# Completion signalling of the up-projection in the routed-expert feed-forward stage (ffn1): tensor engine to scalar engine

A Trainium2 kernel in raw Bass, reviewed for correctness before it was run.

## The reference

~~~python
import numpy as np
import jax
import jax.numpy as jnp
def _softmax(x, axis=-1):
    return jax.nn.softmax(x, axis=axis)
def _gelu(x):
    return jax.nn.gelu(x, approximate=True)
def _silu(x):
    return jax.nn.silu(x)
def _sigmoid(x):
    return jax.nn.sigmoid(x)
def _layernorm(x, axis=-1, eps=1e-05):
    m = jnp.mean(x, axis=axis, keepdims=True)
    v = jnp.var(x, axis=axis, keepdims=True)
    return (x - m) / jnp.sqrt(v + eps)
def _scatter_add(tgt, idx, src, axis=0):
    return tgt.at[idx].add(src)
def _segment_sum(src, seg, n):
    return jax.ops.segment_sum(src, seg, n)
kernel_name = 'mk_macaron_d2_jaxref_r8_e40b61'
def setup_inputs(seed: int=0):
    np.random.seed(seed)
    _w = jnp.asarray
    def _L0_attn_setup():
        import jax, jax.numpy as jnp
        import numpy as np
        B, S, D = (4, 512, 128)
        H, HD = (16, 64)
        EPS = 1e-06
        def _feature_map(t):
            return jax.nn.elu(t) + 1.0
        key = jax.random.key(seed)
        ks = jax.random.split(key, 9)
        sd = 1.0 / np.sqrt(D)
        x = jax.random.normal(ks[0], (B, S, D), dtype=jnp.float32)
        wq = jax.random.normal(ks[1], (D, H, HD), dtype=jnp.float32) * sd
        bq = jnp.zeros((H, HD), dtype=jnp.float32)
        wk = jax.random.normal(ks[2], (D, H, HD), dtype=jnp.float32) * sd
        bk = jnp.zeros((H, HD), dtype=jnp.float32)
        wv = jax.random.normal(ks[3], (D, H, HD), dtype=jnp.float32) * sd
        bv = jnp.zeros((H, HD), dtype=jnp.float32)
        wo = jax.random.normal(ks[4], (H, HD, D), dtype=jnp.float32) * (1.0 / np.sqrt(H * HD))
        bo = jnp.zeros((D,), dtype=jnp.float32)
        return {'x': x, 'wq': wq, 'bq': bq, 'wk': wk, 'bk': bk, 'wv': wv, 'bv': bv, 'wo': wo, 'bo': bo}
    _L0_attn_in = _L0_attn_setup()
    def _L0_ffn_setup():
        import jax, jax.numpy as jnp
        import numpy as np
        D = 128
        H = 16
        DH = D // H
        DC = D // 4
        HID = 256
        G = 2
        EPG = 4
        E = G * EPG
        TOPK = 2
        EPS = 1e-06
        B, T = (2, 256)
        def _rope_sincos(t, dh):
            inv_freq = 1.0 / 10000.0 ** (jnp.arange(0, dh, 2, dtype=jnp.float32) / dh)
            ang = jnp.arange(t, dtype=jnp.float32)[:, None] * inv_freq[None, :]
            return (jnp.sin(ang), jnp.cos(ang))
        def _apply_rope(x, sin, cos):
            x1 = x[..., ::2]
            x2 = x[..., 1::2]
            r = jnp.stack([x1 * cos - x2 * sin, x1 * sin + x2 * cos], axis=-1)
            return r.reshape(x.shape)
        def _swiglu(x):
            a, b = jnp.split(x, 2, axis=-1)
            return jax.nn.silu(a) * b
        def _rmsnorm(x, w):
            return x * jax.lax.rsqrt(jnp.mean(x * x, axis=-1, keepdims=True) + EPS) * w
        key = jax.random.key(seed)
        ks = jax.random.split(key, 14)
        s = 0.02
        return {'src': jax.random.normal(ks[0], (B, T, D), jnp.float32), 'Wq': jax.random.normal(ks[1], (D, D), jnp.float32) * s, 'Wk_c': jax.random.normal(ks[2], (D, DC), jnp.float32) * s, 'Wv_c': jax.random.normal(ks[3], (D, DC), jnp.float32) * s, 'Wk': jax.random.normal(ks[4], (DC, D), jnp.float32) * s, 'Wv': jax.random.normal(ks[5], (DC, D), jnp.float32) * s, 'Wo': jax.random.normal(ks[6], (D, D), jnp.float32) * s, 'W_shared_in': jax.random.normal(ks[7], (D, 2 * HID), jnp.float32) * s, 'W_shared_out': jax.random.normal(ks[8], (HID, D), jnp.float32) * s, 'W1_shared': jax.random.normal(ks[9], (D, 2 * HID), jnp.float32) * s, 'W2_experts': jax.random.normal(ks[10], (E, HID, D), jnp.float32) * s, 'Wg_gate': jax.random.normal(ks[11], (D, G), jnp.float32) * s, 'We_gate': jax.random.normal(ks[12], (D, E), jnp.float32) * s, 'group_bias': jnp.zeros((G,), jnp.float32), 'expert_bias': jnp.zeros((E,), jnp.float32), 'norm1_w': jnp.ones((D,), jnp.float32), 'norm2_w': jnp.ones((D,), jnp.float32)}
    _L0_ffn_in = _L0_ffn_setup()
    def _L1_attn_setup():
        import jax, jax.numpy as jnp
        import numpy as np
        HIDDEN = 128
        NUM_HEADS = 16
        HEAD_SIZE = 64
        key = jax.random.key(seed)
        ks = jax.random.split(key, 5)
        B, S = (2, 256)
        scale = 1.0 / np.sqrt(HIDDEN)
        x = jax.random.normal(ks[0], (B, S, HIDDEN), dtype=jnp.float32)
        W_qkv = jax.random.normal(ks[1], (HIDDEN, 3 * NUM_HEADS * HEAD_SIZE), dtype=jnp.float32) * scale
        b_qkv = jnp.zeros((3 * NUM_HEADS * HEAD_SIZE,), dtype=jnp.float32)
        W_out = jax.random.normal(ks[2], (NUM_HEADS * HEAD_SIZE, HIDDEN), dtype=jnp.float32) * scale
        b_out = jnp.zeros((HIDDEN,), dtype=jnp.float32)
        return {'x': x, 'W_qkv': W_qkv, 'b_qkv': b_qkv, 'W_out': W_out, 'b_out': b_out}
    _L1_attn_in = _L1_attn_setup()
    def _L1_ffn_setup():
        import jax, jax.numpy as jnp
        import numpy as np
        B, S, D, E, F = (2, 128, 128, 14, 256)
        key = jax.random.key(seed)
        k0, k1, k2, k3 = jax.random.split(key, 4)
        h = jax.random.normal(k0, (B, S, D), jnp.float32)
        gate_w = jax.random.normal(k1, (E, D), jnp.float32) * 0.02
        w1 = jax.random.normal(k2, (E, D, F), jnp.float32) * (1.0 / np.sqrt(D).astype(np.float32))
        b1 = jnp.zeros((E, F), jnp.float32)
        w2 = jax.random.normal(k3, (E, F, D), jnp.float32) * (1.0 / np.sqrt(F).astype(np.float32))
        b2 = jnp.zeros((E, D), jnp.float32)
        return {'h': h, 'gate_w': gate_w, 'w1': w1, 'b1': b1, 'w2': w2, 'b2': b2}
    _L1_ffn_in = _L1_ffn_setup()
    _d = {'L0_attn_x': _L0_attn_in['x'], 'L0_attn_wq': _L0_attn_in['wq'], 'L0_attn_bq': _L0_attn_in['bq'], 'L0_attn_wk': _L0_attn_in['wk'], 'L0_attn_bk': _L0_attn_in['bk'], 'L0_attn_wv': _L0_attn_in['wv'], 'L0_attn_bv': _L0_attn_in['bv'], 'L0_attn_wo': _L0_attn_in['wo'], 'L0_attn_bo': _L0_attn_in['bo'], 'L0_ffn_Wq': _L0_ffn_in['Wq'], 'L0_ffn_Wk_c': _L0_ffn_in['Wk_c'], 'L0_ffn_Wv_c': _L0_ffn_in['Wv_c'], 'L0_ffn_Wk': _L0_ffn_in['Wk'], 'L0_ffn_Wv': _L0_ffn_in['Wv'], 'L0_ffn_Wo': _L0_ffn_in['Wo'], 'L0_ffn_W_shared_in': _L0_ffn_in['W_shared_in'], 'L0_ffn_W_shared_out': _L0_ffn_in['W_shared_out'], 'L0_ffn_W1_shared': _L0_ffn_in['W1_shared'], 'L0_ffn_W2_experts': _L0_ffn_in['W2_experts'], 'L0_ffn_Wg_gate': _L0_ffn_in['Wg_gate'], 'L0_ffn_We_gate': _L0_ffn_in['We_gate'], 'L0_ffn_group_bias': _L0_ffn_in['group_bias'], 'L0_ffn_expert_bias': _L0_ffn_in['expert_bias'], 'L0_ffn_norm1_w': _L0_ffn_in['norm1_w'], 'L0_ffn_norm2_w': _L0_ffn_in['norm2_w'], 'L1_attn_W_qkv': _L1_attn_in['W_qkv'], 'L1_attn_b_qkv': _L1_attn_in['b_qkv'], 'L1_attn_W_out': _L1_attn_in['W_out'], 'L1_attn_b_out': _L1_attn_in['b_out'], 'L1_ffn_gate_w': _L1_ffn_in['gate_w'], 'L1_ffn_w1': _L1_ffn_in['w1'], 'L1_ffn_b1': _L1_ffn_in['b1'], 'L1_ffn_w2': _L1_ffn_in['w2'], 'L1_ffn_b2': _L1_ffn_in['b2']}
    _x0 = _d['L0_attn_x']
    _d['L0_attn_x'] = jax.random.normal(jax.random.fold_in(jax.random.key(seed), 1), (4, 1024, 128), dtype=_x0.dtype)
    del _x0
    return _d
def reference(L0_attn_x, L0_attn_wq, L0_attn_bq, L0_attn_wk, L0_attn_bk, L0_attn_wv, L0_attn_bv, L0_attn_wo, L0_attn_bo, L0_ffn_Wq, L0_ffn_Wk_c, L0_ffn_Wv_c, L0_ffn_Wk, L0_ffn_Wv, L0_ffn_Wo, L0_ffn_W_shared_in, L0_ffn_W_shared_out, L0_ffn_W1_shared, L0_ffn_W2_experts, L0_ffn_Wg_gate, L0_ffn_We_gate, L0_ffn_group_bias, L0_ffn_expert_bias, L0_ffn_norm1_w, L0_ffn_norm2_w, L1_attn_W_qkv, L1_attn_b_qkv, L1_attn_W_out, L1_attn_b_out, L1_ffn_gate_w, L1_ffn_w1, L1_ffn_b1, L1_ffn_w2, L1_ffn_b2):
    def _L0_attn_ref(x, wq, bq, wk, bk, wv, bv, wo, bo):
        import jax, jax.numpy as jnp
        import numpy as np
        B, S, D = (4, 512, 128)
        H, HD = (16, 64)
        EPS = 1e-06
        def _feature_map(t):
            return jax.nn.elu(t) + 1.0
        q = jnp.einsum('nsf,fhd->nshd', x, wq) + bq
        k = jnp.einsum('nsf,fhd->nshd', x, wk) + bk
        v = jnp.einsum('nsf,fhd->nshd', x, wv) + bv
        qm = _feature_map(q)
        km = _feature_map(k)
        kv = jnp.einsum('nshd,nshm->nhmd', km, v)
        z = 1.0 / (jnp.einsum('nlhd,nhd->nlh', qm, jnp.sum(km, axis=1)) + EPS)
        y = jnp.einsum('nlhd,nhmd,nlh->nlhm', qm, kv, z)
        out = jnp.einsum('nlhm,hmf->nlf', y, wo) + bo
        return out
    def _L0_ffn_ref(src, Wq, Wk_c, Wv_c, Wk, Wv, Wo, W_shared_in, W_shared_out, W1_shared, W2_experts, Wg_gate, We_gate, group_bias, expert_bias, norm1_w, norm2_w):
        import jax, jax.numpy as jnp
        import numpy as np
        D = 128
        H = 16
        DH = D // H
        DC = D // 4
        HID = 256
        G = 2
        EPG = 4
        E = G * EPG
        TOPK = 2
        EPS = 1e-06
        B, T = (2, 256)
        def _rope_sincos(t, dh):
            inv_freq = 1.0 / 10000.0 ** (jnp.arange(0, dh, 2, dtype=jnp.float32) / dh)
            ang = jnp.arange(t, dtype=jnp.float32)[:, None] * inv_freq[None, :]
            return (jnp.sin(ang), jnp.cos(ang))
        def _apply_rope(x, sin, cos):
            x1 = x[..., ::2]
            x2 = x[..., 1::2]
            r = jnp.stack([x1 * cos - x2 * sin, x1 * sin + x2 * cos], axis=-1)
            return r.reshape(x.shape)
        def _swiglu(x):
            a, b = jnp.split(x, 2, axis=-1)
            return jax.nn.silu(a) * b
        def _rmsnorm(x, w):
            return x * jax.lax.rsqrt(jnp.mean(x * x, axis=-1, keepdims=True) + EPS) * w
        Bb, Tt, C = src.shape
        q = (src @ Wq).reshape(Bb, Tt, H, DH).transpose(0, 2, 1, 3)
        k = (src @ Wk_c @ Wk).reshape(Bb, Tt, H, DH).transpose(0, 2, 1, 3)
        v = (src @ Wv_c @ Wv).reshape(Bb, Tt, H, DH).transpose(0, 2, 1, 3)
        sin, cos = _rope_sincos(Tt, DH)
        q = _apply_rope(q, sin, cos)
        k = _apply_rope(k, sin, cos)
        attn = jnp.einsum('bhqd,bhkd->bhqk', q, k) / np.sqrt(DH).astype(np.float32)
        attn = jax.nn.softmax(attn, axis=-1)
        sa = jnp.einsum('bhqk,bhkd->bhqd', attn, v)
        sa = sa.transpose(0, 2, 1, 3).reshape(Bb, Tt, C) @ Wo
        x = _rmsnorm(src + sa, norm1_w)
        S = Bb * Tt
        flat = x.reshape(S, C)
        shared = _swiglu(flat @ W_shared_in) @ W_shared_out
        g_probs = jax.nn.softmax(flat @ Wg_gate + group_bias, -1)
        g_idx = jnp.argmax(g_probs, axis=-1)
        e_logits = flat @ We_gate + expert_bias
        e_group = jnp.arange(E) // EPG
        in_group = e_group[None, :] == g_idx[:, None]
        e_probs = jax.nn.softmax(jnp.where(in_group, e_logits, -jnp.inf), -1)
        g_prob = jnp.take_along_axis(g_probs, g_idx[:, None], axis=1)
        p_expert = e_probs * g_prob
        topv, topi = jax.lax.top_k(p_expert, TOPK)
        w = jnp.zeros((S, E), flat.dtype).at[jnp.arange(S)[:, None], topi].set(topv)
        h = _swiglu(flat @ W1_shared)
        routed = jnp.zeros_like(shared)
        for e in range(E):
            routed = routed + h @ W2_experts[e] * w[:, e:e + 1]
        out = x + (shared + routed).reshape(Bb, Tt, C)
        return _rmsnorm(out, norm2_w)
    def _L1_attn_ref(x, W_qkv, b_qkv, W_out, b_out):
        import jax, jax.numpy as jnp
        import numpy as np
        HIDDEN = 128
        NUM_HEADS = 16
        HEAD_SIZE = 64
        B, S, _ = x.shape
        qkv = x @ W_qkv + b_qkv
        qkv = qkv.reshape(B, S, 3 * NUM_HEADS, HEAD_SIZE)
        Q = qkv[:, :, :NUM_HEADS, :]
        K = qkv[:, :, NUM_HEADS:2 * NUM_HEADS, :]
        V = qkv[:, :, 2 * NUM_HEADS:, :]
        scores = jnp.einsum('bqhi,bkhi->bhqk', Q, K) / jnp.sqrt(jnp.float32(HEAD_SIZE))
        mask = jnp.triu(jnp.full((S, S), -10000.0, dtype=scores.dtype), k=1)
        scores = scores + mask
        probs = jax.nn.softmax(scores, axis=-1)
        vals = jnp.einsum('bkhi,bhqk->bqhi', V, probs)
        vals = vals.reshape(B, S, NUM_HEADS * HEAD_SIZE)
        return vals @ W_out + b_out
    def _L1_ffn_ref(h, gate_w, w1, b1, w2, b2):
        import jax, jax.numpy as jnp
        import numpy as np
        B, S, D, E, F = (2, 128, 128, 14, 256)
        Bb, Ss, Dd = h.shape
        x = h.reshape(Bb * Ss, Dd)
        logits = x @ gate_w.T
        probs = jax.nn.softmax(logits, axis=-1)
        top2_p, top2_i = jax.lax.top_k(probs, 2)
        w = top2_p / jnp.maximum(top2_p.sum(-1, keepdims=True), 1e-10)
        hh = jnp.einsum('nd,edf->nef', x, w1) + b1
        hh = jax.nn.gelu(hh, approximate=False)
        all_out = jnp.einsum('nef,efd->ned', hh, w2) + b2
        n = jnp.arange(x.shape[0])
        out0 = all_out[n, top2_i[:, 0]]
        out1 = all_out[n, top2_i[:, 1]]
        moe_out = w[:, 0:1] * out0 + w[:, 1:2] * out1
        result = jnp.clip(x + moe_out, -100.0, 100.0).reshape(Bb, Ss, Dd)
        return result
    x = L0_attn_x
    x = x + 0.5 * _L0_ffn_ref(_layernorm(x, axis=-1), L0_ffn_Wq, L0_ffn_Wk_c, L0_ffn_Wv_c, L0_ffn_Wk, L0_ffn_Wv, L0_ffn_Wo, L0_ffn_W_shared_in, L0_ffn_W_shared_out, L0_ffn_W1_shared, L0_ffn_W2_experts, L0_ffn_Wg_gate, L0_ffn_We_gate, L0_ffn_group_bias, L0_ffn_expert_bias, L0_ffn_norm1_w, L0_ffn_norm2_w)
    x = x + _L0_attn_ref(_layernorm(x, axis=-1), L0_attn_wq, L0_attn_bq, L0_attn_wk, L0_attn_bk, L0_attn_wv, L0_attn_bv, L0_attn_wo, L0_attn_bo)
    x = x + 0.5 * _L0_ffn_ref(_layernorm(x, axis=-1), L0_ffn_Wq, L0_ffn_Wk_c, L0_ffn_Wv_c, L0_ffn_Wk, L0_ffn_Wv, L0_ffn_Wo, L0_ffn_W_shared_in, L0_ffn_W_shared_out, L0_ffn_W1_shared, L0_ffn_W2_experts, L0_ffn_Wg_gate, L0_ffn_We_gate, L0_ffn_group_bias, L0_ffn_expert_bias, L0_ffn_norm1_w, L0_ffn_norm2_w)
    x = x + 0.5 * _L1_ffn_ref(_layernorm(x, axis=-1), L1_ffn_gate_w, L1_ffn_w1, L1_ffn_b1, L1_ffn_w2, L1_ffn_b2)
    x = x + _L1_attn_ref(_layernorm(x, axis=-1), L1_attn_W_qkv, L1_attn_b_qkv, L1_attn_W_out, L1_attn_b_out)
    x = x + 0.5 * _L1_ffn_ref(_layernorm(x, axis=-1), L1_ffn_gate_w, L1_ffn_w1, L1_ffn_b1, L1_ffn_w2, L1_ffn_b2)
    return x
_drawn_inputs = setup_inputs
def setup_inputs(seed=0):
    import zlib
    import numpy as np
    out = dict(_drawn_inputs(seed))
    spreads = {'L0_attn_bq': (0.0, 2.0),
     'L0_attn_bk': (0.0, 2.0),
     'L0_attn_bv': (0.0, 0.1),
     'L0_attn_bo': (0.0, 0.1),
     'L0_ffn_group_bias': (0.0, 0.8),
     'L0_ffn_expert_bias': (0.0, 0.8),
     'L0_ffn_norm1_w': (1.0, 0.2),
     'L0_ffn_norm2_w': (1.0, 0.2),
     'L1_attn_b_qkv': (0.0, 0.1),
     'L1_attn_b_out': (0.0, 0.1),
     'L1_ffn_b1': (0.0, 0.409),
     'L1_ffn_b2': (0.0, 0.299)}
    factors = {'L0_attn_wq': 6.91,
     'L0_attn_wk': 4.683,
     'L0_ffn_Wq': 8.0,
     'L0_ffn_Wk_c': 8.0,
     'L0_ffn_Wv_c': 8.0,
     'L0_ffn_Wk': 8.0,
     'L0_ffn_Wv': 8.0,
     'L0_ffn_Wo': 8.0,
     'L0_ffn_W_shared_in': 5.421,
     'L0_ffn_W_shared_out': 5.377,
     'L0_ffn_W1_shared': 8.0,
     'L0_ffn_W2_experts': 8.0,
     'L0_ffn_Wg_gate': 8.0,
     'L0_ffn_We_gate': 8.0}
    for name, (base, spread) in spreads.items():
        noise = np.random.default_rng([zlib.crc32(name.encode()), seed]).standard_normal(out[name].shape)
        drawn = base * np.exp(spread * noise) if base else spread * noise
        out[name] = jnp.asarray(drawn.astype(out[name].dtype))
    for name, factor in factors.items():
        out[name] = (out[name] * factor).astype(out[name].dtype)
    return out
~~~

## The kernel before

This version passed the check below.

Parts that the change does not touch are left out, as marked.

~~~python
from contextlib import ExitStack
from itertools import count
import numpy as np
import concourse.bass as bass
from concourse import mybir
F32 = mybir.dt.float32
BF16 = mybir.dt.bfloat16
ALU = mybir.AluOpType
ACT = mybir.ActivationFunctionType
AX = mybir.AxisListType
P = 128
BATCH, SEQ, D = 4, 1024, 128
TOKENS = BATCH * SEQ
BT = 512
TPB = BT // P
NBLK = TOKENS // BT
NT = TOKENS // P
HALVES = SEQ // BT
H0, DH = 16, 8
GH = 4
NG = H0 // GH
PARTS = 3
STK = PARTS * PARTS * DH
KMAX = STK
KROWS = KMAX + PARTS
VW = 32
KT = SEQ // P
HID, E0, EPG = 256, 8, 4
GA = 2
H1, HD = 16, 64
NP = H1 // 2
E1, F1 = 14, 256
MAXT = 30
assert MAXT >= (2 * SEQ + E1 * (P - 1)) // P
LN_EPS, RMS_EPS, LIN_EPS = 1e-5, 1e-6, 1e-6
LOWEST = -3e38
# ... lines 37 to 49 left out
def build(nc, a, out):
    SEMS.clear()
    FRONT.clear()
    with ExitStack() as ctx:
        X = ctx.enter_context(nc.sbuf_tensor("X", [P, NT + TPB, D], F32))
        XN = ctx.enter_context(nc.sbuf_tensor("XN", [P, NT, D], F32))
        XNT = ctx.enter_context(nc.sbuf_tensor("XNT", [P, TOKENS], F32))
        IDN = ctx.enter_context(nc.sbuf_tensor("IDN", [P, P], F32))
        PS = ctx.enter_context(nc.psum_tensor("PS", [P, 8, BT], F32))
        PW = ctx.enter_context(nc.sbuf_tensor("PW", [P, TPB], F32))
        scratch = dict(
            QQ=nc.dram_tensor("q_parts", [BATCH * H0, PARTS, DH, SEQ], BF16, kind="Internal").ap(),
            KK=nc.dram_tensor("k_parts", [BATCH * H0, DH, PARTS, SEQ], BF16, kind="Internal").ap(),
            V=nc.dram_tensor("v_heads", [BATCH * NG, SEQ, GH * DH], F32, kind="Internal").ap(),
            GT=[nc.dram_tensor(f"expert_tokens{b}", [MAXT * P, D], F32, kind="Internal").ap() for b in range(BATCH)],
            YT=[nc.dram_tensor(f"expert_outputs{b}", [MAXT * P, D], F32, kind="Internal").ap() for b in range(BATCH)],
            Z=nc.dram_tensor("z_sums", [HALVES, 2, BT], F32, kind="Internal").ap(),
            O=nc.dram_tensor("o_heads", [BATCH * NG + 1, P, SEQ], F32, kind="Internal").ap(),
# ... lines 68 to 89 left out
STAGES = count()
SEMS, FRONT = [], []
def stage(nc, ctx, sems=SEMS):
    number = next(STAGES)
    def sb(name, shape, dt=F32):
        return ctx.enter_context(nc.sbuf_tensor(f"{name}_{number}", shape, dt))
    def sem(name):
        sems.append(nc.alloc_semaphore(f"{name}_{number}"))
# ... lines 98 to 103 left out
def start(nc, a, g):
    X, IDN, PW = g["X"], g["IDN"], g["PW"]
# ... lines 106 to 118 left out
class LayerNorm:
    COPIES = NBLK
# ... lines 121 to 195 left out
class Output:
    HELD = 4
# ... lines 198 to 223 left out
def rope(nc, a, g, output, ln):
    with ExitStack() as ctx:
        sb, sem = stage(nc, ctx)
        buffers = dict(
            Q=sb("ra_q", [P, 2, GH, SEQ], BF16),
            K=sb("ra_k", [P, 2, GH, SEQ], BF16),
            QO=sb("ra_qo", [P, 2, GH // 2, SEQ], BF16),
            KO=sb("ra_ko", [P, 2, GH // 2, SEQ], BF16),
            VA=sb("ra_va", [P, 2, KT, GH, VW]),
            PR=sb("ra_p", [P, 2, GH, BT]),
# ... lines 234 to 236 left out
class Projection:
    HELD = 4
# ... lines 239 to 261 left out
    SETS = 3
    def sync(self, sp, first):
# ... lines 264 to 287 left out
        K = self.buffers["K"]
# ... lines 289 to 296 left out
    def tensor(self, pe):
        IDN, PS, XNT = self.g["IDN"], self.g["PS"], self.g["XNT"]
# ... lines 299 to 331 left out
    def gpsimd(self, pool):
# ... lines 333 to 335 left out
        VA = self.buffers["VA"]
# ... lines 337 to 339 left out
    def vector(self, dve, maxima):
        PS, W = self.g["PS"], self.W
# ... lines 342 to 428 left out
def rope_attention(nc, g, buffers, sb, sem, project, output_rows):
    IDN, PS, QQ, KK, V, O = (g[k] for k in ("IDN", "PS", "QQ", "KK", "V", "O"))
    ITERS = BATCH * NG
    STEPS = HALVES * KT
    PH = GH // 2
    TILES = PH * KT * HALVES
    LOADS = PH * 2 + 2
    HD2 = P // 2
    MROWS = 2 * PARTS * DH
    EVEN, ODD = slice(0, MROWS), slice(HD2, HD2 + MROWS)
    LATE = 4
    def pairs_of(uses):
        return [list(uses[i:i + 2]) for i in range(0, len(uses), 2)]
    REST = [(1, c) for c in range(TILES // 2, TILES)]
    FIRST = [(0, c) for c in range(TILES)]
    BEGIN = [(1, c) for c in range(TILES // 2)]
    HALF = pairs_of(REST + FIRST + BEGIN)
    HALF[(TILES // 2 + LATE) // 2 - 1].append(("turn", 1))
    HALF[(TILES // 2 + TILES + LATE) // 2 - 1].append(("turn", 0))
    RING = [use for half in HALF for use in half]
    assert len(HALF) == 2 * STEPS and [len(half) for half in HALF].count(2) == len(HALF) - 2
    assert len(RING) % 3 == 0
    PRO = FIRST + BEGIN[:LATE] + [("turn", 0)] + BEGIN[LATE:]
    LAST = pairs_of(REST) + [[("turn", 1)]]
# ... lines 453 to 459 left out
    Q, K, QO, KO, VA, PR = (buffers[k] for k in ("Q", "K", "QO", "KO", "VA", "PR"))
# ... lines 461 to 479 left out
    TURNED = {use[1]: h // 2 + 1 for h, half in enumerate(HALF) for use in half if use[0] == "turn"}
# ... lines 481 to 733 left out
def ffn0(nc, a, g, output, coming, next_norm):
    X, XN, XNT, IDN, PS, PW = (g[k] for k in ("X", "XN", "XNT", "IDN", "PS", "PW"))
    front = None if next_norm else coming
    ot, s_ot, HELD = output.ot, output.s_ot, output.HELD
    G = GA + E0
    FT = HID // P
    EB = BT // D
    HB = E0 // EB
    UNITS = [(k, f) for k in range(2) for f in range(FT)]
    assert len(UNITS) == TPB
    HT = NT // 2
    SPARE = 3
    STATS, NORMS = {(1, 0): 0, (2, 0): 1}, {(1, 2): 0, (2, 2): 1}
    TURNS = {(1, 3): 0, (2, 3): 1}
    FILL = {(1, 3): ("x", 0), (2, 3): ("x", 1), (3, 0): ("l", 0), (4, 1): ("r", 0)}
    EXPS = (3, 2)
    ROUTED = {(3, 1): (0,), (3, 2): (1,), (3, 3): (2,), (4, 0): (3, 4), (4, 2): (5,), (4, 3): (6, 7), (5, 0): (8,)}
    SENDS = {4: [(0, i) for i in range(KT)], 5: [(0, i) for i in range(KT, 2 * KT)], 6: [(1, i) for i in range(2 * KT)]}
# ... lines 752 to 755 left out
    LAST = NBLK - 2
    with ExitStack() as ctx:
        sb, sem = stage(nc, ctx)
        LG = sb("f0_lg", [P, NT, G])
# ... lines 760 to 776 left out
        W = sb("e0_w", [P, NT, E0])
# ... lines 778 to 800 left out
        s_w, s_o, s_rc, s_sa, s_saT, s_T, s_pr, s_ya, s_ssa, s_msa, s_ra, s_x1, s_x1T, s_xt, s_lt, s_lg = (
            sem("ao_" + n) for n in ("weights", "o_turned", "recip", "normalised", "sa_turned", "saT_ready",
                                     "projected", "y_ready", "squares", "mean", "rms", "x1_ready", "x1_turned",
                                     "xnt_copied", "logits", "logits_read"))
        s_d, s_e, s_c, s_up, s_sg, s_h, s_dn, s_sh, s_ac, s_y, s_ss, s_ms, s_r, s_z, s_n2, s_x = (
            sem("e0_" + n) for n in ("differences", "exps", "chain", "up_done", "silu_done", "hidden", "down_done", "shared_done", "combined",
                                     "y_ready", "squares", "mean", "rms", "z_ready", "norm_halved", "x_added"))
        def banks(n):
            return (6, 7) if n < LAST else (0, 1)
        with nc.Block() as block:
# ... lines 811 to 830 left out
            def _(pe):
# ... lines 832 to 867 left out
                def up(n, i):
# ... lines 869 to 871 left out
                    for c in range(2):
                        mm = pe.matmul(PS[:, 4 + 2 * (i % 2) + c, :], wi[:, k, (FT * c + f) * P:(FT * c + f + 1) * P],
                                       XNT[:, BT * n:BT * (n + 1)], start=True, stop=True)
                    mm.then_inc(s_up, 1)
                for k in range(NBLK + 3):
                    if k < NBLK:
# ... lines 878 to 928 left out
                for n in range(NBLK):
# ... lines 930 to 933 left out
                    for j in range(TPB):
                        if n + 1 < NBLK:
                            up(n + 1, j)
                        for h in range(HB):
                            pe.wait_ge(s_ac, E0 * (TPB * n + j - 1) + EB * (h + 1) if j else E0 * TPB * n)
                            for f in range(FT):
                                mm = pe.matmul(PS[:, h, :], hT[:, u, FT + f, j * P:(j + 1) * P],
                                               w2[:, f, h * EB:(h + 1) * EB, :], start=(f == 0), stop=(f == FT - 1))
                            mm.then_inc(s_dn, 1)
                        shared(n, j)
                        fill(n, j)
            @block.vector
            def _(dve):
# ... lines 947 to 1037 left out
                for n in range(NBLK):
                    u = n % 2
                    ch.wait()
                    for j in range(TPB):
                        if n + 1 < NBLK:
                            if j == 0 and n:
                                dve.wait_ge(s_dn, TPB * HB * n)
                            hidden(n + 1, j)
                        for x in range(E0):
                            if x % EB == 0:
                                dve.wait_ge(s_dn, HB * (TPB * n + j) + x // EB + 1)
                            if x:
                                dve.wait_ge(s_ac, E0 * (TPB * n + j) + x)
# ... lines 1051 to 1100 left out
            def _(act):
# ... lines 1102 to 1124 left out
                def silu(n, i):
                    act.wait_ge(s_up, len(UNITS) * n + i + 1)
                    if n or i >= 2:
                        act.wait_ge(s_h, len(UNITS) * n + i - 1)
# ... lines 1129 to 1172 left out
class LinearWeights:
    def __init__(self, a, room, sb, sem):
        self.a = a
        C = H1 * HD
# ... lines 1177 to 1199 left out
def linear_attention(nc, a, g, ln, next_norm, weights):
    X, XN, XNT, IDN, PS = (g[k] for k in ("X", "XN", "XNT", "IDN", "PS"))
    C = H1 * HD
    CB = C // BT
    PB = BT // P
    RB = 3
    QB = 4
    CHUNKS = 4
    QS = HALVES * NP
    SUMS, MULTIPLY, DENOM = 2, 5, NP + 1
    PREP = {1: 0, 3: 1, 5: 2, 6: 3}
    with ExitStack() as ctx:
# ... lines 1212 to 1217 left out
        M = sb("la_m", [P, 2, NP, D])
        BW = sb("la_bw", [P, NP, D])
# ... lines 1220 to 1223 left out
        AT = sb("la_at", [P, NP, 2, HD])
        ks = sb("la_ks", [P, NP])
        ksm = sb("la_ksm", [P, NP, VW])
        G = sb("la_g", [P, NP, D])
# ... lines 1228 to 1232 left out
        (s_one, s_xb, s_pm, s_pc, s_bw, s_pj, s_rd, s_ex, s_re, s_km, s_at, s_sum, s_ks, s_ksb, s_ksm, s_ate, s_gm, s_g,
         s_q, s_eq, s_qm, s_dn, s_de, s_z, s_sp, s_sc, s_o, s_add) = (sem("la_" + n) for n in (
             "ones", "x_biased", "prepared", "prep_copied", "bias_blocks", "projected", "psum_read", "exp_k", "relu_k",
             "k_ready", "gathered", "k_summed", "ksum_done", "ksum_copied", "ksum_rows", "gather_copied", "g_done", "g_ready",
# ... lines 1237 to 1240 left out
        with nc.Block() as block:
# ... lines 1242 to 1251 left out
            def _(pe):
# ... lines 1253 to 1313 left out
                def denominators(b, c):
# ... lines 1315 to 1321 left out
                    for p in range(NP):
                        r = 32 * (p % PB)
                        mm = pe.matmul(PS[r:r + VW, 7, :], ksm[:, p, :], qm[:, c, p, :], start=(p < PB), stop=(p >= PB))
                    mm.then_inc(s_dn, 1)
                def spread(b, c, half):
                    n = HALVES * b + c
# ... lines 1328 to 1443 left out
            def _(dve):
# ... lines 1445 to 1448 left out
                def denominators(b, c):
                    n = HALVES * b + c
                    dve.wait_ge(s_dn, n + 1)
                    dve.wait_ge(s_z, CHUNKS * n)
                    dve.tensor_scalar(de[:, :], PS[:, 7, :], LIN_EPS, None, ALU.add).then_inc(s_de, 1)
# ... lines 1454 to 1471 left out
                for b in range(BATCH):
# ... lines 1473 to 1484 left out
                    for k in range(QS):
# ... lines 1486 to 1492 left out
                        if k + 1 == SUMS:
# ... lines 1494 to 1497 left out
                            if b:
                                dve.wait_ge(s_dn, HALVES * b)
                            dve.tensor_tensor(ksm[:, :, :], rows[:, :, :], bc(ks[:, :], [[1, NP], [0, VW]]),
                                              ALU.mult).then_inc(s_ksm, 1)
# ... lines 1502 to 1527 left out
class Front:
    def __init__(self, a, g, sb, sem):
        self.a, self.g = a, g
        FT = F1 // P
# ... lines 1532 to 1596 left out
    PARTS = 9
# ... lines 1598 to 1699 left out
                           bc(self.sel[:, b, j, :], [[0, KT - j], [1, E1]]), start=False, stop=(j == KT - 1), skip_group_check=True)
        mm.then_inc(signal, 1)
    def prepare(self, act):
        act.wait_ge(self.s_g, 16 * 4)
        act.activation(self.trib[:, :, :], self.tri[:, :, :], ACT.Copy).then_inc(self.s_tri, 1)
    def copy(self, act, m, bank, filled):
        act.wait_ge(*filled)
        act.activation(self.g["XNT"][:, BT * m:BT * (m + 1)], self.g["PS"][:, bank, :], ACT.Copy).then_inc(self.s_copied, 1)
    def read_logits(self, act, b, bank, filled):
        act.wait_ge(*filled)
        if b:
            act.wait_ge(self.s_d, b)
        act.activation(self.lg[:, :, :].rearrange("p n e -> p (n e)"), self.g["PS"][:, bank, 0:KT * E1], ACT.Copy).then_inc(self.s_lread, 1)
    def exps(self, act, b):
        act.wait_ge(self.s_d, b + 1)
        act.activation(self.p[:, :, :], self.p[:, :, :], ACT.Exp).then_inc(self.s_e, 1)
    def read_ranks(self, act, b, bank, filled):
        act.wait_ge(*filled)
        if b:
            act.wait_ge(self.s_slot, b)
        act.activation(self.rk[:, :, :].rearrange("p n e -> p (n e)"), self.g["PS"][:, bank, 0:self.SEL], ACT.Copy).then_inc(self.s_rread, 1)
    def read(self, kind, i):
        return {"x": (self.s_copied, i + 1), "l": (self.s_lread, i + 1), "r": (self.s_rread, i + 1)}[kind]
def ffn1(nc, a, g, front, BEGIN, filled, out=None, next_norm=None):
    X, XN, XNT, IDN, PS, GT, YT = (g[k] for k in ("X", "XN", "XNT", "IDN", "PS", "GT", "YT"))
    FT = F1 // P
    B1, B2 = front.B1, front.B2
    TILES = BATCH * MAXT
    PAIRS = TILES // 2
    CHUNKS = [4] * 7 + [2]
    NC = len(CHUNKS)
    assert sum(CHUNKS) == MAXT
    HEADS = [MAXT * b + sum(CHUNKS[:c]) for b in range(BATCH) for c in range(NC)]
    SIZES = CHUNKS * BATCH
    CHUNK = [c for c, size in enumerate(SIZES) for _ in range(size)]
    UB, YB, WB, YR = 3, 2, 8, 4
    AHEAD = 2
    SPARE = 7
    assert BATCH == 4
    FILL, READ, EXPS, NORM, PART = {"x": (4, 6), "l": (8,), "r": (16,)}, {"x": (5, 7), "l": (10,), "r": (18,)}, 12, 2, (
        10, 12, 13, 14, 15, 18, 19, 20, 21)
    USES = sorted((BEGIN[b] + at, b, kind, i) for b in BEGIN for kind, ats in FILL.items() for i, at in enumerate(ats)
                  if BEGIN[b] + at >= 0)
    RATE, BURST, LANDING = 1.6, 1, 2.5
    def ready(what, b):
        if what == "send":
            return BEGIN[b] + PART[-1] + 1 if b in BEGIN else 0
        return MAXT // 2 * (b + 1) + 1
    PLAN, COMBINE, at = [], {}, 0.0
    todo = {}
    for step in range(2 * KT * 6):
        if step < 2 * KT:
            what, b = "send", 2
        elif todo.get(("send", 3), 0) < 2 * KT and (at >= ready("send", 3) or todo.get(("fetch", 0), 0) == 2 * KT):
            what, b = "send", 3
        else:
            what, b = "fetch", min(b for b in range(BATCH) if todo.get(("fetch", b), 0) < 2 * KT)
        i = todo.get((what, b), 0)
        todo[what, b] = i + 1
        at = max(at, ready(what, b))
        PLAN.append((what, b, i, min(int(at if step % BURST == 0 else PLAN[-1][3]), PAIRS)))
        if what == "fetch" and i % 2 and b < BATCH - 1:
            COMBINE[int(2 * (at + LANDING))] = (b, i // 2)
        at += 1 / RATE
    assert len(COMBINE) == (BATCH - 1) * KT and len(set(PLAN)) == 2 * KT * 6
    LOADS = {3: (0,), 4: (1, 2), 5: (3, 4), 6: (5, 6, 7)}
    TURN = {HEADS[c] // 2 - 3: c for c in range(2, len(HEADS))}
    with ExitStack() as ctx:
        sb, sem = stage(nc, ctx)
        g["USES"].append("f1")
        wall, b2, wt, slot, te = front.wall, front.b2, front.wt, front.slot, front.te
        xg = sb("f1_xg", [P, NC, TPB, D])
        xT = sb("f1_xT", [P, 2, BT])
        wb = sb("f1_wb", [P, WB, B2])
        hh = sb("f1_hh", [P, UB, 2, FT, P])
        yb = sb("f1_yb", [P, YR, TPB, D])
        yk = sb("f1_yk", [P, 2, KT, 2, D])
        acc = sb("f1_acc", [P, KT, D])
        (s_tr, s_xt, s_wc, s_up, s_h, s_dn, s_ev, s_ac, s_cl, s_ad) = (sem("f1_" + n) for n in (
            "x_turned", "x_copied", "w_copied", "up_done", "hidden", "down_done", "y_ready", "combined", "clipped", "x_added"))
        s_out = sem("f1_result_stored")
        s_xg = [sem(f"f1_x_loaded{c}") for c in range(NC)]
        s_ys = [sem(f"f1_y_stored{r}") for r in range(YR)]
        s_yk = [[sem(f"f1_y_back{u}_{j}") for j in range(KT)] for u in range(2)]
        with nc.Block() as block:
            @block.sync
            def _(sp):
                def rows(tensors, c):
                    b = c // NC
                    first = HEADS[c] - MAXT * b
                    return tensors[b][P * first:P * (first + SIZES[c]), :].rearrange("(t p) d -> p t d", p=P)
                def load(c):
                    b, k = divmod(c, NC)
                    sp.wait_ge(front.s_sc[b], 16 * 2 * KT)
                    if b:
                        sp.wait_ge(s_tr, c - NC + 1)
                    sp.dma_start(xg[:, k, 0:SIZES[c], :], rows(GT, c)).then_inc(s_xg[k], 16)
                def store(c):
                    sp.wait_ge(s_ev, HEADS[c] + SIZES[c])
                    sp.dma_start(rows(YT, c), yb[:, c % YR, 0:SIZES[c], :]).then_inc(s_ys[c % YR], 16)
                def result(b):
                    if out is not None:
                        sp.wait_ge(s_ad, HALVES * (b + 1))
                        sp.dma_start(out[b].rearrange("(t p) d -> p t d", p=P), X[:, KT * b:KT * (b + 1), :]).then_inc(s_out, 16)
                for c in range(NC):
                    load(c)
                for b in range(BATCH):
                    for k in range(NC):
                        store(NC * b + k)
                        if b + 1 < BATCH:
                            for k2 in LOADS.get(k, ()):
                                load(NC * (b + 1) + k2)
                    if b >= 2:
                        result(b - 2)
                result(BATCH - 2)
                result(BATCH - 1)
                for r in range(YR):
                    sp.wait_ge(s_ys[r], 16 * NC * BATCH // YR)
                if out is not None:
                    sp.wait_ge(s_out, 16 * BATCH)
            @block.tensor
            def _(pe):
                def routing(k):
                    for at, (pair, b, kind, i) in enumerate(USES):
                        if pair == k:
                            if at:
                                _, b0, kind0, i0 = USES[at - 1]
                                pe.wait_ge(*front.read(kind0, HALVES * b0 + i0 if kind0 == "x" else b0))
                            if kind == "x":
                                front.turn(pe, HALVES * b + i, SPARE, front.s_turned)
                            elif kind == "l":
                                front.logits(pe, b, SPARE, front.s_l)
                            else:
                                front.ranks(pe, b, SPARE, front.s_rk)
                def turn(c):
                    b, k = divmod(c, NC)
                    pe.wait_ge(s_xg[k], 16 * (b + 1))
                    if c >= 2:
                        pe.wait_ge(s_xt, c - 1)
                    for j in range(SIZES[c]):
                        mm = pe.transpose(PS[:, c % 2, j * P:(j + 1) * P], xg[:, k, j, :], IDN[:, :])
                    mm.then_inc(s_tr, 1)
                def up(k):
                    if k >= UB:
                        pe.wait_ge(s_h, k - UB + 1)
                    for t in range(2):
                        i = 2 * k + t
                        c = CHUNK[i]
                        j = i - HEADS[c]
                        pe.wait_ge(s_xt, c + 1)
                        pe.wait_ge(s_wc, i + 1)
                        for f in range(FT):
                            mm = pe.matmul(PS[:, 2 + k % UB, (FT * t + f) * P:(FT * t + f + 1) * P],
                                           wb[:, i % WB, f * P:(f + 1) * P], xT[:, c % 2, j * P:(j + 1) * P],
                                           start=True, stop=True)
                    mm.then_inc(s_up, 1)
                def down(k):
                    pe.wait_ge(s_h, k + 1)
                    if k >= YB:
                        pe.wait_ge(s_ev, 2 * (k - YB + 1))
                    for t in range(2):
                        for f in range(FT):
                            mm = pe.matmul(PS[:, 5 + k % YB, t * D:(t + 1) * D], hh[:, k % UB, t, f, :],
                                           wb[:, (2 * k + t) % WB, F1 + f * P:F1 + (f + 1) * P],
                                           start=(f == 0), stop=(f == FT - 1))
                    mm.then_inc(s_dn, 1)
                turn(0)
                turn(1)
                for k in range(AHEAD):
                    up(k)
                for k in range(PAIRS):
                    if k in TURN:
                        turn(TURN[k])
                    if k + AHEAD < PAIRS:
                        up(k + AHEAD)
                    down(k)
                    routing(k)
                if next_norm:
                    for n in range(next_norm.done):
                        if n:
                            pe.wait_ge(next_norm.copied, n)
                        else:
                            pe.wait_ge(*front.read("r", BATCH - 1))
                        next_norm.turn(pe, n, SPARE)
            @block.scalar
            def _(act):
                def routing(k):
                    for b, first in BEGIN.items():
                        if k - first in READ["x"]:
                            m = HALVES * b + READ["x"].index(k - first)
                            front.copy(act, m, SPARE, (front.s_turned, m + 1 - filled["x"]))
                        elif k - first in READ["l"]:
                            front.read_logits(act, b, SPARE, (front.s_l, b + 1 - filled["l"]))
                        elif k - first == EXPS:
                            front.exps(act, b)
                        elif k - first in READ["r"]:
                            front.read_ranks(act, b, SPARE, (front.s_rk, b + 1 - filled["r"]))
                def turned(c):
                    act.wait_ge(s_tr, c + 1)
                    if c >= 2:
                        act.wait_ge(s_up, HEADS[c - 1] // 2)
                    act.activation(xT[:, c % 2, 0:P * SIZES[c]], PS[:, c % 2, 0:P * SIZES[c]], ACT.Copy).then_inc(s_xt, 1)
                turned(0)
                turned(1)
                for k in range(PAIRS):
                    act.wait_ge(s_up, k + 1)
                    if k >= UB:
                        act.wait_ge(s_dn, k - UB + 1)
                    for t in range(2):
                        for f in range(FT):
                            ins = act.activation(hh[:, k % UB, t, f, :], PS[:, 2 + k % UB, (FT * t + f) * P:(FT * t + f + 1) * P],
                                                 ACT.Gelu, bias=wb[:, (2 * k + t) % WB, B1 + f:B1 + f + 1])
                    ins.then_inc(s_h, 1)
                    routing(k)
                    if k in TURN:
                        turned(TURN[k])
                if next_norm:
                    for n in range(next_norm.done):
                        next_norm.copy(act, n, SPARE)
            @block.gpsimd
            def _(pool):
                def fetch(b, j, k):
                    n = KT * b + j
                    if (j, k) == (0, 0):
                        for r in range(YR):
                            pool.wait_ge(s_ys[r], 16 * (NC // YR) * (b + 1))
                    if b >= 2 and k == 0:
                        pool.wait_ge(s_ac, 2 * (n - 2 * KT + 1))
                    pool.indirect_dma_start(yk[:, b % 2, j, k, :], None, YT[b],
                                            bass.IndirectOffsetOnAxis(slot[:, k, n:n + 1], 0)).then_inc(s_yk[b % 2][j], 16)
                for what, b, i, pair in PLAN:
                    if (what, b, i) == ("send", 2, 0 if 2 in BEGIN else 3):
                        for m in (6, 7):
                            front.rstd(pool, m)
                    if pair:
                        pool.wait_ge(s_ev, 2 * pair)
                    if what == "send":
                        front.send(pool, b, i)
                    else:
                        fetch(b, i // 2, i % 2)
                if next_norm:
                    for n in range(next_norm.done):
                        next_norm.rstd(pool, n)
            @block.vector
            def _(dve):
                def routing(k):
                    for b, first in BEGIN.items():
                        if 0 <= k - first < HALVES:
                            front.stats(dve, HALVES * b + k - first)
                        elif NORM <= k - first < NORM + HALVES:
                            front.normalise(dve, HALVES * b + k - first - NORM)
                        elif k - first in PART:
                            front.route(dve, b, PART.index(k - first))
                def weights(i):
                    b, k = divmod(i, MAXT)
                    if k % 4 == 0:
                        if k == 0:
                            dve.wait_ge(front.s_te, b + 1)
                        some = expert[0:min(4, MAXT - k)]
                        dve.load(some, te[0:1, b, k:k + len(some)])
                        for r in some:
                            experts.append(dve.snap(r, min_val=0, max_val=E1 - 1))
                    if i >= WB:
                        dve.wait_ge(s_ev, i - WB + 1)
                    dve.tensor_copy(wb[:, i % WB, :], wall[:, bass.ds(experts[i], 1), :].rearrange("p e c -> p (e c)")
                                    ).then_inc(s_wc, 1)
                def tile_out(i):
                    c = CHUNK[i]
                    j = i - HEADS[c]
                    if j == 0 and c >= YR:
                        dve.wait_ge(s_ys[c % YR], 16 * (c // YR))
                    dve.wait_ge(s_dn, i // 2 + 1)
                    dve.tensor_tensor(yb[:, c % YR, j, :], PS[:, 5 + i // 2 % YB, i % 2 * D:(i % 2 + 1) * D],
                                      b2[:, bass.ds(experts[i], 1), :].rearrange("p e c -> p (e c)"), ALU.add).then_inc(s_ev, 1)
                def combine(b, j):
                    n = KT * b + j
                    dve.wait_ge(s_yk[b % 2][j], 32 * (b // 2 + 1))
                    dve.scalar_tensor_tensor(acc[:, j, :], yk[:, b % 2, j, 0, :], wt[:, 0, n:n + 1], XN[:, n, :],
                                             ALU.mult, ALU.add).then_inc(s_ac, 1)
                    dve.wait_ge(s_ac, 2 * n + 1)
                    dve.scalar_tensor_tensor(acc[:, j, :], yk[:, b % 2, j, 1, :], wt[:, 1, n:n + 1], acc[:, j, :],
                                             ALU.mult, ALU.add).then_inc(s_ac, 1)
                    if j % TPB == TPB - 1:
                        rows = slice(j - TPB + 1, j + 1)
                        xb = X[:, n - TPB + 1:n + 1, :]
                        dve.wait_ge(s_ac, 2 * n + 2)
                        dve.tensor_scalar(acc[:, rows, :], acc[:, rows, :], 100.0, -100.0, ALU.min, ALU.max).then_inc(s_cl, 1)
                        dve.wait_ge(s_cl, n // TPB + 1)
                        dve.scalar_tensor_tensor(xb, acc[:, rows, :], 0.5, xb, ALU.mult, ALU.add).then_inc(s_ad, 1)
                expert, experts = [dve.alloc_register(name=f"expert{k}_{len(g['USES'])}") for k in range(4)], []
                dve.wait_ge(front.s_w, 16 * 6)
                for i in range(WB - 2):
# ... lines 1992 to 2015 left out
def causal(nc, a, g, front, ln):
    X, XNT, IDN, PS = (g[k] for k in ("X", "XNT", "IDN", "PS"))
    ITERS = BATCH * NP
    STEPS = [(qc, kt) for qc in range(HALVES) for kt in range(TPB * (qc + 1))]
    NS = len(STEPS)
    FIRST = [STEPS.index((qc, 0)) for qc in range(HALVES)]
    SLOTS = 4
    EARLY = [("t", t, 0) for t in range(TPB)]
    LATE = [[("t", t, c) for t in range(TPB, KT)] for c in range(HALVES)]
    PREP = [("q", 0), ("k", 0)] + EARLY + [("q", 1), ("k", 1)] + LATE[0] + LATE[1] + [("m", 0), ("v", 0), ("v", 1)]
    HOOK = [[], PREP[0:2], PREP[2:4], PREP[4:8], PREP[8:10], PREP[10:12], PREP[12:14], PREP[14:]]
    assert len(HOOK) == NBLK and [use for uses in HOOK for use in uses] == PREP
    RING = [
# ... lines 2029 to 2035 left out
    GROUPS, SLOT = len(RING), range(4)
# ... lines 2037 to 2041 left out
    HOSTED = 3
    FILL = {(2, 1): ("x", 0), (2, 4): ("x", 1), (3, 1): ("l", 0), (6, 1): ("r", 0)}
# ... lines 2044 to 2050 left out
    AHEAD = [(1, ("q", 0)), (1, ("k", 0))]
    def banks(use):
        return 2 if use[0] in "ty" else 1
    TAIL = [(ITERS - 1, ("z", 1)), (ITERS - 1, ("y", 1))]
    NUMBER, total = {}, 0
    for of in [(0, use) for use in PREP] + AHEAD + [of for n in range(ITERS) for pair in range(GROUPS) for part in SLOT
                                                    for of in uses(n, pair, part)] + TAIL:
        NUMBER[of] = total
        total += banks(of[1])
    QKS = [of for of in NUMBER if of[1][0] in "qk"]
    CAST = {of: i + 1 for i, of in enumerate(QKS)}
    ADDS = [0]
    for i in range(ITERS * NS):
        ADDS.append(ADDS[-1] + (STEPS[i % NS] != (1, 0)))
    CUTS = [0]
# ... lines 2066 to 2068 left out
    with ExitStack() as ctx:
# ... lines 2070 to 2080 left out
        Q = sb("ca_q", [P, 2, SEQ])
        K = sb("ca_k", [P, 2, SEQ])
        MR = sb("ca_mr", [P, 2, SEQ], BF16)
        qb = sb("ca_qb", [P, SEQ], BF16)
        kb = sb("ca_kb", [P, SEQ], BF16)
        VA = sb("ca_v", [P, 2, KT, P])
        PR = sb("ca_p", [P, SLOTS, 2, BT])
        S = sb("ca_s", [P, HALVES, 2, BT])
# ... lines 2089 to 2107 left out
        HEADS = [slice(HD * h, HD * (h + 1)) for h in range(2)]
        SETS = 2
# ... lines 2110 to 2119 left out
        with nc.Block() as block:
# ... lines 2121 to 2162 left out
            def _(pe):
                def fill(n, use):
# ... lines 2165 to 2179 left out
                    elif kind == "t":
                        _, t, c = use
                        pe.wait_ge(s_cast, max(CAST[n, ("q", t // TPB)], CAST[n, ("k", c)]))
                        width = min(BT, (t + 1) * P - c * BT)
                        for h, r in enumerate(HEADS):
                            pe.matmul(PS[:, bank[h], 0:width], qb[r, t * P:(t + 1) * P], kb[r, c * BT:c * BT + width],
                                      start=True, stop=True).then_inc(s_ring, 1)
# ... lines 2187 to 2195 left out
                    elif kind == "z":
                        qc = use[1]
                        pe.wait_ge(s_sum, ADDS[NS * n + FIRST[qc] + TPB * (qc + 1)])
                        for h, r in enumerate(HEADS):
                            mm = pe.matmul(PS[r, bank[0], :], ones[:, :], S[:, qc, h, :], start=True, stop=True,
                                           skip_group_check=True)
                        mm.then_inc(s_ring, 1)
                    else:
                        qc = use[1]
                        pe.wait_ge(s_ot, HALVES * n + qc + 1)
                        for j in range(TPB):
                            for h, r in enumerate(HEADS):
                                mm = pe.matmul(PS[:, bank[h], j * D:(j + 1) * D], ot[r, qc, j * P:(j + 1) * P], wo[r, p, :],
                                               start=True, stop=True)
                                if j == TPB - 1:
                                    mm.then_inc(s_ring, 1)
                def scores(n, s):
# ... lines 2213 to 2218 left out
                    queries = slice(qc * BT + off, (qc + 1) * BT)
                    for h, r in enumerate(HEADS):
                        pe.matmul(PS[:, bank[h], off:BT], K[r, u, kt * P:(kt + 1) * P], Q[r, u, queries], start=True, stop=False)
                    if s == 0:
                        pe.wait_ge(s_mr[u], 16 * 2 * PARTS * (n // 2 + 1))
                    for h, r in enumerate(HEADS):
                        mm = pe.matmul(PS[:, bank[h], off:BT], rows[r, :], MR[r, u, queries], start=False, stop=True)
                    mm.then_inc(s_st, 1)
                def weigh(step):
# ... lines 2228 to 2236 left out
                    if s == 0:
                        for i in range(HALVES):
                            pe.wait_ge(*been_read(NUMBER[n, ("v", i)]))
                    for h, r in enumerate(HEADS):
                        mm = pe.matmul(PS[r, 4, off:BT], VA[:, n % 2, kt, r], PR[:, step % SLOTS, h, off:BT],
                                       start=(kt == 0), stop=last, skip_group_check=True)
# ... lines 2243 to 2263 left out
                pe.wait_ge(s_cb, 1)
                for of in AHEAD:
                    fill(*of)
                for n in range(ITERS):
# ... lines 2268 to 2287 left out
            def _(act):
# ... lines 2289 to 2325 left out
                ln.scalar(act, between)
                for of in AHEAD:
                    read(*of)
                for n in range(ITERS):
# ... lines 2330 to 2390 left out
            def _(dve):
# ... lines 2392 to 2407 left out
                ROUTED = ((3, 1), (4, 0), (4, 1), (5, 0), (5, 1), (6, 1), (7, 0), (7, 1))
# ... lines 2409 to 2486 left out
                for use in HOOK[NBLK - 1][-3:]:
                    read(0, use)
                for of in AHEAD:
                    read(*of)
                late = None
# ... lines 2492 to 2506 left out
def constants():
# ... lines 2508 to 2517 left out
    return {
# ... lines 2519 to 2524 left out
        "c_max_rows": np.tile(np.repeat(np.arange(HD)[:, None] < PARTS, P, axis=1), (2, 1)).astype(np.float32),
# ... lines 2526 to 2530 left out
_INS = ["L0_attn_x", "L0_attn_wq", "L0_attn_bq", "L0_attn_wk", "L0_attn_bk", "L0_attn_wv", "L0_attn_bv", "L0_attn_wo",
# ... lines 2532 to 2536 left out
def kernel(**inputs):
# ... lines 2538 to 2541 left out
    for name, value in [(n, inputs[n]) for n in _INS] + list(constants().items()):
        array = np.ascontiguousarray(value)
        arrays[f"in_{name}"] = array
        args[name] = nc.dram_tensor(f"in_{name}", array.shape, mybir.dt.from_np(array.dtype), kind="ExternalInput").ap()
    out = nc.dram_tensor("out_0_dram", [BATCH, SEQ, D], F32, kind="ExternalOutput").ap()
# ... lines 2547 to 2550 left out
~~~

## The change

The change removes most increments of `s_up`. The tensor engine always issues `up(k + AHEAD)` just before `down(k)`, so the increment of `s_dn` that ends `down(k - AHEAD)` also proves that `up(k)` has finished. A helper `upped(k)` names the semaphore and value to wait for. The scalar engine then needs one wait per pair instead of two, because the new `s_dn` wait also covers reuse of the hidden buffer.

~~~diff
--- before.py
+++ after.py
@@ -1780,8 +1780,10 @@
         s_out = sem("f1_result_stored")
         s_xg = [sem(f"f1_x_loaded{c}") for c in range(NC)]
         s_ys = [sem(f"f1_y_stored{r}") for r in range(YR)]
         s_yk = [[sem(f"f1_y_back{u}_{j}") for j in range(KT)] for u in range(2)]
+        def upped(k):
+            return (s_up, k + 1) if k < AHEAD else (s_dn, k - AHEAD + 1)
         with nc.Block() as block:
             @block.sync
             def _(sp):
                 def rows(tensors, c):
@@ -1851,9 +1853,10 @@
                         for f in range(FT):
                             mm = pe.matmul(PS[:, 2 + k % UB, (FT * t + f) * P:(FT * t + f + 1) * P],
                                            wb[:, i % WB, f * P:(f + 1) * P], xT[:, c % 2, j * P:(j + 1) * P],
                                            start=True, stop=True)
-                    mm.then_inc(s_up, 1)
+                    if k < AHEAD:
+                        mm.then_inc(s_up, 1)
                 def down(k):
                     pe.wait_ge(s_h, k + 1)
                     if k >= YB:
                         pe.wait_ge(s_ev, 2 * (k - YB + 1))
@@ -1896,16 +1899,14 @@
                             front.read_ranks(act, b, SPARE, (front.s_rk, b + 1 - filled["r"]))
                 def turned(c):
                     act.wait_ge(s_tr, c + 1)
                     if c >= 2:
-                        act.wait_ge(s_up, HEADS[c - 1] // 2)
+                        act.wait_ge(*upped(HEADS[c - 1] // 2 - 1))
                     act.activation(xT[:, c % 2, 0:P * SIZES[c]], PS[:, c % 2, 0:P * SIZES[c]], ACT.Copy).then_inc(s_xt, 1)
                 turned(0)
                 turned(1)
                 for k in range(PAIRS):
-                    act.wait_ge(s_up, k + 1)
-                    if k >= UB:
-                        act.wait_ge(s_dn, k - UB + 1)
+                    act.wait_ge(*upped(k))
                     for t in range(2):
                         for f in range(FT):
                             ins = act.activation(hh[:, k % UB, t, f, :], PS[:, 2 + k % UB, (FT * t + f) * P:(FT * t + f + 1) * P],
                                                  ACT.Gelu, bias=wb[:, (2 * k + t) % WB, B1 + f:B1 + f + 1])
~~~

## The check

The check is the build for the chip, then a run in the instruction-level simulator with its race detector on. The run must end, and the outputs must be finite and agree with the reference within bounds. The ways it can end:

A. it passes
B. a data race: two accesses to the same memory (SBUF, PSUM or DRAM) that nothing orders, a PSUM bank conflict among them
C. a semaphore race: a wait that different increments can meet, or an increment or clear that is not ordered with a wait and can change what the wait sees
D. deadlock or hang: instructions wait on each other for ever, whether the build finds the cycle, the simulator stops, or the run times out
E. NaN or inf turns up in an output or on the way
F. wrong values: finite, but they differ from the reference by more than the check allows
G. a read of memory that was never written or still holds another tile's data, or an access out of bounds
H. the build refuses the kernel: no space, an operand or instruction that the hardware rules do not allow, or a check of the builder such as low-precision accumulation
I. the chip stops the program with an error

## The review, before the run

**Does `s_dn` prove `up(k)`?** The tensor loop runs `up(k + AHEAD)`, then `down(k)`, with `AHEAD = 2`. So `up(k)` for k >= 2 is issued in trip k-2, directly before `down(k-2)`, whose last matmul raises `s_dn` to k-1. `upped(k)` returns `(s_dn, k - AHEAD + 1)`, which is k-1, so the value matches. The Trainium skill's page "TensorE: Matmul & The Clock Gate" says matmuls start and end in program order, so a later matmul's increment covers an earlier write. The old code already relied on this: `up` issues four matmuls and signals on the last.

**Ends of the range.** Pairs 0 and 1 use `(s_up, 1)` and `(s_up, 2)`, and exactly those two increments remain. With `PAIRS = 60`, the last wait is k=59 on `s_dn >= 58`. `up(59)` is issued in trip 57, before `down(57)` raises `s_dn` to 58.

**Reuse of `hh`.** Gelu k overwrites `hh[:, k % UB]` with `UB = 3`, so `down(k-3)` must be finished, which is `s_dn >= k-2`. The removed wait asked for that. The new wait asks for k-1, which is stronger. Pairs 0 to 2 write fresh slots.

**PSUM banks 2 to 4.** `up(k)` still waits `s_h >= k-2` before it writes over gelu k-3's bank. While gelu k reads bank 2+k%3, the next `up` writes bank 2+(k+1)%3. `up(k+3)`, which returns to gelu k's bank, waits `s_h >= k+1`. There is no collision.

**Reuse of `xT`.** `turned(c)` must follow the last `up` of chunk c-2, which is pair `HEADS[c-1] // 2 - 1`. The call passes that pair.
- c=2 gives `upped(1)`, which is `s_up >= 2`.
- c=3 gives `upped(3)`, which is `s_dn >= 2`.
- c=8 follows the two-tile chunk 7: `HEADS[7] = 28`, pair 13, `s_dn >= 12`. It runs after gelu 12 (`TURN` key 30//2-3 = 12) and needs `down(11)`, which sits in tensor trip 11, before that trip's successor issues `turn(8)`.

Chunk sizes are even, so no pair straddles two chunks.

**Deadlock, the place deserving the least trust.** Gelu k, for k >= 2, now waits for `down(k-2)` as well as `up(k)`. `down(k-2)` needs two things beyond `up(k)`:
- `s_h >= k-1`, which is gelu k-2, earlier on the same scalar queue.
- `s_ev >= 2*(k-3)` once k >= 4.

The second is already implied by `up(k)`. It waits `s_wc >= 2k+2`, and `weights(2k+1)` waits `s_ev >= 2k+1-8+1 = 2k-6`. So no new condition on the vector engine appears.

For the two-tile case, `down(k-1)` needs `s_ev >= 2(k-2)` and `s_h >= k`. `up(k+1)` already needed the first, and gelu k-1 precedes on the same queue. Tensor `routing(k-2)` comes after `down(k-2)`, so its waits on the scalar engine are not pulled in.

**Start-up.** Tiles 0 to 5 have weights before the vector loop, so `up(0)` to `up(2)` can run. Gelu 0 waits `s_up >= 1`, `down(0)` waits `s_h >= 1`, and gelu 2 then waits `s_dn >= 1`. The chain advances.

**Bias read from `wb`.** The scalar engine gets the vector writes through the tensor engine's `s_wc` wait in `up(k)`, which precedes `down(k-2)`. That chain carries over. Overwriting a slot still needs `s_ev`, which follows `s_dn`, which follows `s_h`.

**Semaphore races.** Only the tensor engine increments `s_up` and `s_dn`, in program order. No increment from elsewhere can meet these waits.

**Other users of `s_up` in this stage.** The sync and gpsimd blocks and the visible vector helpers do not use it. The vector helpers use `s_dn`, `s_ev`, `s_te`, `s_ac` and `s_wc`, among others. The tail of the vector block is not shown; a wait on `s_up` there would hang, but nothing it consumes comes straight from `up`. The `s_up` of ffn0 is a separate semaphore with its own increments.

**Build and numerics.** No operand, shape, dtype, bank or arithmetic order changes. `upped` is in scope and returns a pair, unpacked as elsewhere with `wait_ge(*...)`.

Chances: A 95%, B 1.5%, C 0.5%, D 2%, E 0.2%, F 0.3%, G 0.2%, H 0.2%, I 0.1%.

Forecast: A

## The result

The version passed the check. It also gave the right result on a Trainium2 chip.

## Which parts matter

Each of these was run through the same check:

- the change without its part at lines 1855 to 1855 (from `mm.then_inc(s_up, 1)`) of the kernel before: passed the check
- the change without its part at lines 1900 to 1900 (from `act.wait_ge(s_up, HEADS[c - 1] // 2)`) of the kernel before: deadlocked ("DeadlockException: Deadlock detected! / simulate(): machine quiescent with 14 timeline(s) still parked — deadlock: /   core 0 I-27456: parked on SemWait { wait: SyncWait { sync_type: semaphore, id: 130, ant_name: Some("f1_y_ready_13"), wait_mode: sem_ge_imm, wait_value: Some(12), wait_reg: None }, receive_overhead_ns: 0 }")
- the change without its part at lines 1905 to 1907 (from `act.wait_ge(s_up, k + 1)`) of the kernel before: deadlocked ("DeadlockException: Deadlock detected! / simulate(): machine quiescent with 10 timeline(s) still parked — deadlock: /   core 0 I-27454: parked on SemWait { wait: SyncWait { sync_type: semaphore, id: 130, ant_name: Some("f1_y_ready_13"), wait_mode: sem_ge_imm, wait_value: Some(8), wait_reg: None }, receive_overhead_ns: 0 }")

## Why

**What proves that `up(k)` is done.** In each tensor trip `up(k + AHEAD)` stands directly before `down(k)`, and `AHEAD` is 2. So `up(k)`, for k >= 2, is issued in trip k-2, and the `mm.then_inc(s_dn, 1)` of `down(k-2)` brings `s_dn` to k-1. `upped(k)` asks for `k - AHEAD + 1`, which is k-1. Matmuls complete in issue order, and the Trainium skill's page "PSUM — Partial Sum Buffer" says an increment attached to an engine instruction fires on its completion. A wait on the `down` therefore covers the earlier `up`.

Asking one less, `k - AHEAD`, would let gelu 3 wait for `s_dn >= 1` and read its bank before `up(3)`. Swapping `up` and `down` in the trip would break the proof in the same way. Both are not run.

**Buffers.** Gelu k overwrites `hh[:, k % UB]`, which `down(k-3)` read last. The removed wait asked for k-2; the new one asks for k-1. PSUM banks 2 to 4 are still guarded by `pe.wait_ge(s_h, k - UB + 1)`. `xT` is guarded by `upped(HEADS[c - 1] // 2 - 1)`, the last pair that reads the old chunk.

**No new cycle.** Between `up(k)` and the signal of `down(k-2)` stand only the two waits of `down`. `s_h >= k-1` is raised by gelu k-2, earlier on the scalar queue. `s_ev >= 2*(k-3)` is already implied by the `s_wc` wait in `up(k)`, since the weights of tile 2k+1 wait for `s_ev >= 2k-6`.

The tightest place is a `turned` after a two-tile chunk, first `turned(8)` (then 16 and 24). It follows gelu 12 and asks for `s_dn >= 12`, so for `down(11)`. That needs `s_h >= 12`, which gelu 11 has given.

**What the runs show.**

- With the increment of `s_up` left on every pair, the check passes. The guard `if k < AHEAD` only drops surplus increments; the waits never ask for more than 2.
- With the old wait in `turned`, the run deadlocks. `turned(2)` asks for `HEADS[1] // 2 = 2` and passes. `turned(3)` comes after gelu 3 and asks for 4, but only two increments exist. In code order the tensor engine has done `down(3)` and then, in trip 4, reaches `up(6)`, whose tile 12 is in chunk 3 and needs `s_xt >= 4`. The tensor engine waits for the scalar engine, which waits for an increment that no instruction gives. Tiles 0 to 7 are the last that can be finished. The printed wait for `Some(12)` fits the store of chunk 2, which asks for `8 + 4`.
- With the old waits before the gelu, gelu 2 asks for `s_up >= 3`, which never comes. The tensor engine reaches `down(2)` and waits for `s_h >= 3`. Only tiles 0 to 3 are finished. The printed wait for `Some(8)` fits the store of chunk 1.

Both printed waits are victims further down the line. That they belong to the sync engine is inferred from the values; the tool names no engine.

**Not settled.** The runs show a deadlock when either group of old waits is left; that every wait above `s_up >= 2` had to move follows from the count of increments. None tries another threshold or another order of `up` and `down`, so how tight k-1 is rests on the counting above.

## On a chip

The ordering now leans on a `down` matmul's completion standing for an earlier `up`; that matmuls complete in program order is stated by the Trainium skill's page "TensorE: Matmul & The Clock Gate". A simulator pass alone leaves open whether real timing respects it. The reported right result on a Trainium2 chip agrees with it, but shows the result of that run only.

## The review in hindsight

The forecast was right. The deciding step was placing `up(k)` in trip k-2 "directly before `down(k-2)`" and matching the value k-1 against `upped`. The second was showing that the `s_ev` wait inside `down` was already implied by `s_wc` in `up(k)`, which closed the deadlock question. It also picked out the two-tile chunk, the only case where `turned` waits beyond the pair just processed.

One statement is too broad: that a wait on `s_up` in the unshown vector tail "would hang". Two increments remain, so only a wait above 2 hangs. The run with the old `turned` wait is consistent with this: by the count, its `turned(2)` asks for exactly 2 and passes, and its `turned(3)` asks for 4 and parks.

## What to carry to other kernels

When increments of a semaphore are removed, list every wait on it and compare each value with the new total; here either old wait left in place deadlocked the run, while surplus increments did no harm. When a later instruction's increment replaces an earlier one's, check that both run on one engine that is known to complete them in issue order and that the increment is attached to the later engine instruction itself, count the value, and list the extra waits that stand between them. In a deadlock report the printed waiter may be a victim, so work back to a wait whose value no increment can reach, or to a cycle of waits.
